# A change to a kernel

A Trainium2 kernel in Tile for eight cores. Each change is traced through the code before it is run; then its result is given, and at the end why.

## The inputs

From the reference program:

~~~python
kernel_name = 'mk_prb_d1_jaxref_r4_4ef713'
_drawn_inputs = setup_float32
def setup_float32(seed: int=0):
    np.random.seed(seed)
    _w = jnp.asarray
    def _L0_attn_setup():
        import jax, jax.numpy as jnp
        import numpy as np
        H = 1024
        D = H // 4
        key = jax.random.key(0)
        k1, k2, k3, k4, k5 = jax.random.split(key, 5)
        x = jax.random.normal(k1, (4, 1024, H), dtype=jnp.float32)
        s_in = 1.0 / np.sqrt(H)
        Wqkv = jax.random.normal(k2, (H, 3 * D), dtype=jnp.float32) * s_in
        bqkv = jax.random.normal(k3, (3 * D,), dtype=jnp.float32) * 0.01
        Wo = jax.random.normal(k4, (D, H), dtype=jnp.float32) * (1.0 / np.sqrt(D))
        bo = jax.random.normal(k5, (H,), dtype=jnp.float32) * 0.01
        return {'x': x, 'Wqkv': Wqkv, 'bqkv': bqkv, 'Wo': Wo, 'bo': bo}
    _L0_attn_in = _L0_attn_setup()
    def _L0_ffn_setup():
        import jax, jax.numpy as jnp
        import numpy as np
        HIDDEN = 1024
        INTER = 2752
        def _ternary_quantize(w):
            scale = jnp.mean(jnp.abs(w))
            return jnp.clip(jnp.round(w / scale), -1.0, 1.0) * scale
        key = jax.random.key(0)
        kx, kg, ku, kd = jax.random.split(key, 4)
        x = jax.random.normal(kx, (2, 512, HIDDEN), dtype=jnp.float32)
        w_gate = _ternary_quantize(jax.random.normal(kg, (INTER, HIDDEN), dtype=jnp.float32) * 0.02)
        w_up = _ternary_quantize(jax.random.normal(ku, (INTER, HIDDEN), dtype=jnp.float32) * 0.02)
        w_down = _ternary_quantize(jax.random.normal(kd, (HIDDEN, INTER), dtype=jnp.float32) * 0.02)
        return {'x': x, 'w_gate': w_gate, 'w_up': w_up, 'w_down': w_down}
    _L0_ffn_in = _L0_ffn_setup()
    _d = {'L0_attn_x': _L0_attn_in['x'], 'L0_attn_Wqkv': _L0_attn_in['Wqkv'], 'L0_attn_bqkv': _L0_attn_in['bqkv'], 'L0_attn_Wo': _L0_attn_in['Wo'], 'L0_attn_bo': _L0_attn_in['bo'], 'L0_ffn_w_gate': _L0_ffn_in['w_gate'], 'L0_ffn_w_up': _L0_ffn_in['w_up'], 'L0_ffn_w_down': _L0_ffn_in['w_down']}
    _x0 = _d['L0_attn_x']
    _d['L0_attn_x'] = jax.random.normal(jax.random.fold_in(jax.random.key(0), 1), (4, 512, 1024), dtype=_x0.dtype)
    del _x0
    return _d
def setup_float32(seed=0):
    import zlib
    import numpy as np
    out = dict(_drawn_inputs(seed))
    spreads = {}
    factors = {'L0_attn_bqkv': 5.074, 'L0_attn_bo': 5.771}
    for name, (base, spread) in spreads.items():
        noise = np.random.default_rng([zlib.crc32(name.encode()), seed]).standard_normal(out[name].shape)
        drawn = base * np.exp(spread * noise) if base else spread * noise
        out[name] = jnp.asarray(drawn.astype(out[name].dtype))
    for name, factor in factors.items():
        out[name] = (out[name] * factor).astype(out[name].dtype)
    return out
def setup_inputs():
    return {k: jnp.asarray(v).astype(jnp.bfloat16) for k, v in setup_float32(0).items()}
~~~

## The kernel

This version passes the check below.

~~~python
from contextlib import ExitStack
from concourse import bass, mybir
from concourse.masks import make_identity
from concourse.libnrt import PhysicalAddress, get_dma_mask_from_physical, logical_to_physical_core_id
BF16 = mybir.dt.bfloat16
F32 = mybir.dt.float32
I8 = mybir.dt.int8
I32 = mybir.dt.int32
ALU = mybir.AluOpType
ACTF = mybir.ActivationFunctionType
AX = mybir.AxisListType
TH = 0.5 - 2.0**-17
B, S, C, D, I = 4, 512, 1024, 256, 2752
IH = I // 2
HH = C // 2
NCH = 11
GROUPS = [[0, 3, 6, 9], [1, 4, 7, 8], [2, 5, 10]]
STEPS = [(0, 0), (1, 0), (0, 1), (0, 2), (0, 3), (1, 1), (1, 2), (1, 3), (2, 2), (2, 0), (2, 1)]
ORDER = GROUPS[0] + GROUPS[1] + [GROUPS[2][place] for _, place in STEPS[8:]]
ROWS = [128 if m < NCH - 1 else 96 for m in range(NCH)]
PIECES = [(0, 0, 512), (1, 0, 512), (2, 0, 256), (2, 256, 256), *((3, c, 128) for c in range(0, 512, 128))]
def input_shard_spec():
    return {
        "L0_attn_x": (("core_a", "core_b"), "hbm", None),
        "L0_ffn_w_gate": ("hbm", None),
        "L0_ffn_w_up": ("hbm", None),
        "L0_ffn_w_down": (("core_a", "core_b", "hbm"), None),
    }
def chip_core(arm, rank):
    logical = arm.logical - arm.logical % 8 + rank
    return PhysicalAddress.from_phys(logical_to_physical_core_id(logical, arm.node_id_4), node_id=arm.node_id_4)
def kernel(tc, ins, outs):
    nc = tc.nc
    x = ins["L0_attn_x"]
    wqkv = ins["L0_attn_Wqkv"]
    bqkv = ins["L0_attn_bqkv"]
    wo = ins["L0_attn_Wo"]
    bo = ins["L0_attn_bo"]
    wg = ins["L0_ffn_w_gate"]
    wu = ins["L0_ffn_w_up"]
    wd = ins["L0_ffn_w_down"]
    out = outs[0]
    ET = mybir.EngineType
    with ExitStack() as es:
        const = es.enter_context(tc.sbuf_pool(name="const", bufs=1))
        work = es.enter_context(tc.sbuf_pool(name="work", bufs=2))
        small = es.enter_context(tc.sbuf_pool(name="small", bufs=4))
        mps = es.enter_context(tc.psum_pool(name="mps", bufs=6))
        fps = es.enter_context(tc.psum_pool(name="fps", bufs=2))
        def bank(dtype=F32, pool=mps):
            return pool.tile([128, S] if dtype == F32 else [128, 8, 128], dtype, name="mm")
        x_sb = const.tile([128, 2, C], BF16, name="x_sb")
        for t, q, cols in ((0, nc.sync, slice(0, HH)), (0, nc.scalar, slice(HH, C)), (1, nc.scalar, slice(0, C))):
            q.dma_start(out=x_sb[:, t, cols], in_=x[0, t * 128 : (t + 1) * 128, cols])
        pid_sp = nc.sync.partition_id()
        par_sp, slot_sp, last_sp = pid_sp % 2, pid_sp // 2, pid_sp // 6
        zeros = const.tile([128, S], BF16, name="zeros")
        with tc.manual_schedule(engines={ET.PE, ET.DVE, ET.Activation}):
            nc.vector.memset(zeros[:], 0.0)
            pid_pe = nc.tensor.partition_id()
            par_pe = pid_pe % 2
            pid_act = nc.scalar.partition_id()
            par_act, slot_act, half_act = pid_act % 2, pid_act // 2, pid_act // 2 % 2
            pid_dve = nc.vector.partition_id()
            par_dve, slot_dve = pid_dve % 2, pid_dve // 2
            spare = [const.tile([128, 2], F32, name=f"spare{i}") for i in range(2)]
            nc.vector.memset(spare[0][:, bass.ds(par_dve, 1)], 0.0)
            eps = const.tile([128, 1], F32, name="eps")
            nc.vector.memset(eps[:], 1e-5)
            nc.scalar.activation(out=spare[1][:, bass.ds(par_act, 1)], in_=eps[:], func=ACTF.Sqrt)
            first = [bank(pool=fps) for _ in range(2)]
            nc.tensor.matmul(
                first[0][:, 0:256], lhsT=zeros[:, 0:128], rhs=zeros[:, bass.ds(par_pe * 256, 256)], start=True, stop=True
            )
        wT = [const.tile([128, 4, 2, 8 - g // 2 * 2, 128], BF16, name=f"wT{g}") for g in range(3)]
        def weights(g, place, k):
            if g == 2 and k > 5:
                place, k = 3, place * 2 + k - 6
            return wT[g][:, place, :, k, :]
        wdT = [const.tile([128, 4, 4, NCH, 32], BF16, name=f"wdT{h}") for h in range(2)]
        tail = const.tile([128, 2, S], BF16, name="tail")
        x_own = const.tile([128, 8, 256], BF16, name="x_own")
        xnT = const.tile([128, 2, 8, 256], BF16, name="xnT")
        kvb = const.tile([128, 2, 4, 256], BF16, name="kvb")
        qT = const.tile([128, 2, 256], BF16, name="qT")
        oT = const.tile([128, 2, 2, 256], BF16, name="oT")
        pT = const.tile([128, 4, 256], BF16, name="pT")
        iq_own = const.tile([128, NCH, S], BF16, name="iq_own")
        iq_oth = const.tile([128, NCH, S], BF16, name="iq_oth")
        wo_sb = const.tile([128, 2, C], BF16, name="wo_sb")
        res = const.tile([128, 4, HH], F32, name="res")
        xh = const.tile([128, 2, 8, 128], BF16, name="xh")
        bo_b = const.tile([128, C], BF16, name="bo_b")
        ident = const.tile([128, 128], BF16, name="ident")
        bq6 = const.tile([6, 128], BF16, name="bq6")
        bq = const.tile([128, 6], F32, name="bq")
        with tc.sbuf_pool(name="early", bufs=1) as early:
            wqkv_sb = early.tile([128, 8, 3 * D], BF16, name="wqkv_sb")
            wnat = [early.tile([128, 2, C - g // 2 * 256], BF16, name=f"wnat{g}") for g in range(3)]
            dump = early.tile([128, C], BF16, name="dump")
            wdn = early.tile([128, 22 * 128], BF16, name="wdn")
            wd32 = [early.tile([128, 4, NCH, 32], BF16, name=f"wd32{h}") for h in range(2)]
            def load_w(g):
                row = nc.s_assert_within(
                    slot_sp * 384 + g * 128 - (0, last_sp * 256)[g], 0, IH - 128,
                    skip_runtime_bounds_check_because="last_sp moves slot 3 back",
                )
                return [
                    nc.sync.dma_start(out=wnat[g][:, j, :], in_=w[bass.ds(row, 128), :])
                    for j, w in enumerate((wg, wu))
                ]
            def load_shared_w():
                starts = [i * 384 + 256 + i // 2 * 224 for i in range(4)]
                held = []
                for i in range(3):
                    row = nc.s_assert_within(
                        slot_sp * 384 + 256 + pid_sp // 4 * 224 + last_sp * (starts[i] - starts[3]), 0, IH - 128,
                        skip_runtime_bounds_check_because="slot 3 takes the rows of slot i",
                    )
                    col = nc.s_assert_within(
                        last_sp * (768 - i * 256) + i * 256, 0, C - 256,
                        skip_runtime_bounds_check_because="last_sp is 0 or 1",
                    )
                    for j, w in enumerate((wg, wu)):
                        held.append(
                            nc.sync.dma_start(
                                out=wnat[2][:, j, i * 256 : (i + 1) * 256], in_=w[bass.ds(row, 128), bass.ds(col, 256)]
                            )
                        )
                return held
            def load_qkv(k0):
                return nc.sync.dma_start(
                    out=wqkv_sb[:, k0 : k0 + 2, :],
                    in_=wqkv[k0 * 128 : (k0 + 2) * 128, :].rearrange("(k p) f -> p k f", p=128),
                )
            load_w(0)
            load_w(1)
            nc.sync.dma_start(out=bq6[:], in_=bqkv[:].rearrange("(c p) -> c p", p=128))
            for k0 in range(0, 8, 2):
                load_qkv(k0)
            loads = load_shared_w()
            late_loads = [
                *(
                    nc.sync.dma_start(out=wdn[:, to : to + n], in_=wd[:, bass.ds(half * IH + frm, n)])
                    for to, half, frm, n in (
                        (0, par_sp, 0, IH),
                        (IH, 1 - par_sp, 1280, 96),
                        (1472, 1 - par_sp, 1312, 64),
                        (1536, 1 - par_sp, 0, 1280),
                    )
                ),
                nc.sync.dma_start(out=wo_sb[:], in_=wo[:, :].rearrange("(k p) f -> p k f", p=128)),
                nc.sync.dma_start(out=bo_b[:], in_=bo[:].partition_broadcast(128)),
            ]
            make_identity(nc, ident[:])
            es1 = ExitStack()
            cc = es1.enter_context(
                tc.collective(
                    replica_groups=[list(range(8))],
                    shared_outs=[w[:] for w in wT] + [w[:] for w in wdT] + [xnT[:], kvb[:], oT[:], xh[:], iq_oth[:], tail[:]],
                    sems=16,
                )
            )
            s_near, s_far, s_iq, s_wd = cc.sems[0:2], cc.sems[2:4], cc.sems[4:8], cc.sems[8:10]
            s_c, s_xn, s_kv, s_o, s_xh, s_sent = cc.sems[10:16]
            sent = [0]
            def pair_send(pairs, sem):
                for arm in tc.SwitchCoreId([ET.Pool], n=128):
                    peer = PhysicalAddress(arm.pa.node_id, arm.pa.rid, arm.pa.pnc ^ 1)
                    for dst, src in pairs(arm.pa.pnc & 1):
                        cc.remote_dma(
                            dst, src, remote_sem=sem, pid=peer.pnc, routing_id=peer.rid,
                            dma_engine_mask=get_dma_mask_from_physical(arm.pa.phys, peer.phys), local_sem=s_sent,
                        )
                sent[0] += 16 * len(pairs(0))
            def share_near(g):
                for arm in tc.SwitchCoreId([ET.Pool], n=512):
                    near = chip_core(arm, arm.logical % 8 ^ 2)
                    cc.remote_dma(
                        wT[g][:, 1], wT[g][:, 0], remote_sem=s_near[g], pid=near.pnc, routing_id=near.rid,
                        dma_engine_mask=get_dma_mask_from_physical(arm.pa.phys, near.phys), local_sem=s_sent,
                    )
                sent[0] += 16
            def share_far(g):
                for arm in tc.SwitchCoreId([ET.Pool], n=512):
                    far = [chip_core(arm, arm.logical % 8 ^ d) for d in (4, 6)]
                    cc.remote_dma_fused(
                        [
                            bass.RemoteDMATransfer(
                                dma_engine_mask=get_dma_mask_from_physical(arm.pa.phys, far[0].phys),
                                src=bass.Src(wT[g][:, 0]),
                                dsts=[
                                    bass.Dst(wT[g][:, 2 + i], rid=to.rid, pnc=to.pnc, write_sem=s_far[g].sem)
                                    for i, to in enumerate(far)
                                ],
                            )
                        ],
                        local_sem=s_sent,
                    )
                sent[0] += 8
            def share(piece, sem):
                for arm in tc.SwitchCoreId([ET.Pool], n=512):
                    rank = arm.logical % 8
                    ap = piece(rank // 2)
                    near, *far = (chip_core(arm, rank ^ d) for d in (2, 4, 6))
                    far_mask = get_dma_mask_from_physical(arm.pa.phys, far[0].phys)
                    near_mask = get_dma_mask_from_physical(arm.pa.phys, near.phys) & ~far_mask
                    cc.remote_dma_fused(
                        [
                            bass.RemoteDMATransfer(
                                dma_engine_mask=mask, src=bass.Src(ap),
                                dsts=[bass.Dst(ap, rid=to.rid, pnc=to.pnc, write_sem=sem.sem) for to in group],
                            )
                            for mask, group in ((near_mask, [near]), (far_mask, far))
                        ],
                        local_sem=s_sent,
                    )
                sent[0] += 16
            def transpose_only(g, j):
                ps = bank(BF16)
                for k in range(8):
                    nc.tensor.transpose(ps[:, k, :], wnat[g][:, j, k * 128 : (k + 1) * 128], ident[:])
                return ps
            def place_w(g, j, ps, eng):
                copy = {"act": nc.scalar.copy, "dve": nc.vector.tensor_copy}[eng]
                return copy(out=wT[g][:, 0, j, :, :], in_=ps[:])
            def transpose_shared_w():
                for j in range(2):
                    ps = bank(BF16)
                    for k in range(6):
                        nc.tensor.transpose(ps[:, k, :], wnat[2][:, j, k * 128 : (k + 1) * 128], ident[:])
                    nc.vector.tensor_copy(
                        out=wT[2][:, bass.ds(slot_dve, 1), j, :, :].rearrange("p o a b -> p (o a) b"), in_=ps[:, 0:6, :]
                    )
            def half_moments(t, g, st):
                nc.vector.bn_stats(out=st[:, g, :], in_=x_sb[:, t, g * HH : (g + 1) * HH])
            def moments(st):
                mv = small.tile([128, 2], F32, name="mv")
                nc.vector.bn_aggr(out=mv[:], in_=st[:])
                return mv
            def deviation(mv):
                sd = small.tile([128, 1], F32, name="sd")
                nc.scalar.activation(out=sd[:], in_=mv[:, 1:2], func=ACTF.Sqrt, bias=eps[:])
                return sd
            def inverse(sd):
                rs = small.tile([128, 1], F32, name="rs")
                nc.vector.reciprocal(out=rs[:], in_=sd[:])
                return rs
            def normalize(t, mv, rs):
                xn = work.tile([128, C], BF16, name="xn")
                nc.vector.tensor_scalar(
                    out=xn[:], in0=x_sb[:, t, :],
                    scalar1=mv[:, 0:1], scalar2=rs[:], op0=ALU.subtract, op1=ALU.mult,
                )
                return xn
            def transpose_x(xn):
                ps = bank(BF16)
                for k in range(8):
                    nc.tensor.transpose(ps[:, k, :], xn[:, k * 128 : (k + 1) * 128], ident[:])
                return ps
            def place_x(t, ps, copy):
                copy(out=x_own[:, :, t * 128 : (t + 1) * 128], in_=ps[:])
            def first_block(j, lo, hi):
                out_ = first[j][:].rearrange("p (a b) -> p a b", a=2)[:, bass.ds(par_pe, 1), lo:hi]
                for k in range(8):
                    nc.tensor.matmul(
                        out_.rearrange("p o b -> p (o b)"), lhsT=wT[0][:, 0, j, k, :], rhs=x_own[:, k, lo:hi],
                        start=k == 0, stop=k == 7,
                    )
            def first_block_rest(j):
                out_ = first[j][:].rearrange("p (a b) -> p a b", a=2)[:, bass.ds(1 - par_pe, 1), :]
                for k in range(8):
                    nc.tensor.matmul(
                        out_, lhsT=wT[0][:, 0, j, k, :], rhs=xnT[:, bass.ds(1 - par_pe, 1), k, :],
                        start=k == 0, stop=k == 7,
                    )
            with tc.manual_schedule(engines={ET.PE, ET.DVE, ET.Activation}):
                def keep_warm(n):
                    for _ in range(n):
                        nc.tensor.matmul(first[0][:], lhsT=zeros[:, 0:128], rhs=zeros[:], start=True, stop=True)
                keep_warm(6)
                st = [small.tile([128, 2, 6], F32, name="st") for _ in range(2)]
                half_moments(0, 0, st[0])
                half_moments(0, 1, st[0])
                mv0 = moments(st[0])
                sd0 = deviation(mv0)
                half_moments(1, 0, st[1])
                rs0 = inverse(sd0)
                half_moments(1, 1, st[1])
                xn0 = normalize(0, mv0, rs0)
                mv1 = moments(st[1])
                sd1 = deviation(mv1)
                xn1 = normalize(1, mv1, inverse(sd1))
                w0 = [transpose_only(0, j) for j in range(2)]
                place_w(0, 0, w0[0], "act")
                ps0 = transpose_x(xn0)
                w1 = [transpose_only(1, 0)]
                ps1 = transpose_x(xn1)
                w1.append(transpose_only(1, 1))
                place_w(0, 1, w0[1], "dve")
                place_x(0, ps0, nc.scalar.copy)
                place_x(1, ps1, nc.vector.tensor_copy)
                place_w(1, 0, w1[0], "dve")
                bq_ps = bank(BF16)[:, 0, :]
                nc.tensor.transpose(bq_ps[:, 0:6], bq6[:], ident[0:6, 0:6])
                for j in range(2):
                    first_block(j, 0, 128)
                evac = place_w(1, 1, w1[1], "dve")
                for j in range(2):
                    first_block(j, 128, 256)
                nc.vector.tensor_copy(out=bq[:], in_=bq_ps[:, 0:6])
                nc.vector.tensor_copy(
                    out=xnT[:, bass.ds(par_dve, 1), :, :].rearrange("p o a b -> p (o a) b"), in_=x_own[:]
                )
            def hold_back(held, done):
                for ld in held:
                    tc.add_manual_dep(
                        ld.ins, done.ins.name,
                        mybir.DependencyInfo(mybir.DependencyClass.Sync, mybir.DependencyReason.DATA),
                        reason="behind the first exchanges",
                    )
            hold_back(loads, evac)
            share_near(0)
            pair_send(lambda par: [(xnT[:, par], x_own[:])], s_xn)
            share_far(0)
            es.enter_context(tc.manual_schedule(engines={ET.PE}))
            acc = [bank() for _ in range(6)]
            def project(k, f):
                nc.tensor.matmul(
                    acc[f][:, 0:256], lhsT=wqkv_sb[:, k, f * 128 : (f + 1) * 128],
                    rhs=x_own[:, k, :], start=k == 0, stop=k == 7,
                )
            def keys_values(k):
                for f in (2, 3):
                    project(k, f)
                for t in range(2):
                    nc.tensor.matmul(
                        acc[4 + t][:, 0:D], lhsT=x_own[:, k, t * 128 : (t + 1) * 128],
                        rhs=wqkv_sb[:, k, 2 * D : 3 * D], start=k == 0, stop=k == 7,
                    )
            def queries(k):
                for f in (0, 1):
                    project(k, f)
            for part in (keys_values, queries):
                for k in range(8):
                    part(k)
            for f in range(2):
                nc.scalar.activation(
                    out=kvb[:, bass.ds(par_act, 1), f, :].rearrange("p o b -> p (o b)"),
                    in_=acc[2 + f][:, 0:256], func=ACTF.Identity, bias=bq[:, 2 + f : 3 + f],
                )
            for t in range(2):
                kv_done = nc.scalar.copy(
                    out=kvb[:, bass.ds(par_act, 1), 2 + t, :].rearrange("p o b -> p (o b)"), in_=acc[4 + t][:, 0:D]
                )
            for f in range(2):
                nc.vector.tensor_scalar(
                    out=qT[:, f, :], in0=acc[f][:, 0:256], scalar1=bq[:, f : f + 1], scalar2=None, op0=ALU.add
                )
            hold_back(late_loads, kv_done)
            cc.wait_inc(s_xn, 16, acquire=[xnT[:]])
            pair_send(lambda par: [(kvb[:, par], kvb[:, par])], s_kv)
            share_near(1)
            share_far(1)
            cc.wait_inc(s_kv, 16, acquire=[kvb[:]])
            def behind(later, sooner):
                tc.add_manual_dep(
                    later.ins, sooner.ins.name,
                    mybir.DependencyInfo(mybir.DependencyClass.NoSync, mybir.DependencyReason.DATA),
                    reason="in the order of need",
                )
            def transpose_wd(h, sooner):
                done = nc.vector.transpose(
                    out=wd32[h][:],
                    in_=wdn[:, h * NCH * 128 : (h + 1) * NCH * 128].rearrange("p (k b j) -> p b k j", b=4, j=32),
                )
                behind(done, sooner)
                for q in range(4):
                    for b in range(4):
                        nc.sync.dma_start(
                            out=wdT[h][32 * b : 32 * (b + 1), bass.ds(slot_sp, 1), q, :, :].rearrange(
                                "p o k i -> p (o k i)"
                            ),
                            in_=wd32[h][32 * q : 32 * (q + 1), b, :, :].rearrange("p k i -> p (k i)"),
                        )
            def scores(qt):
                sp = bank()
                for f in range(2):
                    nc.tensor.matmul(
                        sp[:].rearrange("p (a b) -> p a b", a=2), lhsT=qT[:, f, qt * 128 : (qt + 1) * 128],
                        rhs=kvb[:, :, f, :], start=f == 0, stop=f == 1,
                    )
                mx = small.tile([128, 1], F32, name="mx")
                nc.vector.reduce_max(out=mx[:], in_=sp[:], axis=AX.X)
                nm = small.tile([128, 1], F32, name="nm")
                nc.vector.tensor_scalar(out=nm[:], in0=mx[:], scalar1=-1.0 / 16.0, scalar2=None, op0=ALU.mult)
                pe_ = work.tile([128, S], F32, name="y")
                sm = small.tile([128, 1], F32, name="sm")
                nc.scalar.activation(
                    out=pe_[:], in_=sp[:], func=ACTF.Exp, bias=nm[:], scale=1.0 / 16.0, accum_out=sm[:]
                )
                ri = small.tile([128, 1], F32, name="ri")
                nc.vector.reciprocal(out=ri[:], in_=sm[:])
                pn = work.tile([128, S], BF16, name="pn")
                nc.vector.tensor_scalar(out=pn[:], in0=pe_[:], scalar1=ri[:], scalar2=None, op0=ALU.mult)
                return pn
            def transpose_p(qt, pn):
                ps = bank(BF16)
                for k in range(4):
                    nc.tensor.transpose(ps[:, k, :], pn[:, k * 128 : (k + 1) * 128], ident[:])
                return nc.vector.tensor_copy(out=pT[:, :, qt * 128 : (qt + 1) * 128], in_=ps[:, 0:4, :])
            def mix_values():
                for f in range(2):
                    op = bank()
                    for k in range(4):
                        nc.tensor.matmul(
                            op[:, 0:256], lhsT=kvb[:, k // 2, 2 + k % 2, f * 128 : (f + 1) * 128], rhs=pT[:, k, :],
                            start=k == 0, stop=k == 3,
                        )
                    nc.scalar.activation(
                        out=oT[:, bass.ds(par_act, 1), f, :].rearrange("p a q -> p (a q)"),
                        in_=op[:, 0:256], func=ACTF.Identity, bias=bq[:, 4 + f : 5 + f],
                    )
            waves = {4: (0, 4), 7: (4, 8), 9: (8, 10), 10: (10, 11)}
            def quantized(gate, up):
                n, free = gate.shape[0], list(gate.shape[1:])
                def tile_(dtype, name):
                    tl = work.tile([128, S], dtype, name=name)
                    if len(free) == 1:
                        return tl[0:n, 0 : free[0]]
                    return tl[0:n, 0 : free[0] * free[1]].rearrange("p (a b) -> p a b", a=free[0])
                sg, y, a, s, q8 = (tile_(F32, "sg"), tile_(F32, "y"), tile_(F32, "a"), tile_(F32, "s"), tile_(I8, "q8"))
                nc.scalar.activation(out=sg, in_=gate, func=ACTF.Silu, scale=1.0 / 128.0)
                nc.vector.tensor_tensor(out=y, in0=up, in1=sg, op=ALU.mult)
                nc.vector.tensor_scalar(out=a, in0=y, scalar1=TH, scalar2=0.0, op0=ALU.add, op1=ALU.min)
                nc.vector.scalar_tensor_tensor(out=s, in0=y, scalar=-TH, in1=a, op0=ALU.add, op1=ALU.max)
                nc.vector.tensor_scalar(out=q8, in0=s, scalar1=127.0, scalar2=-128.0, op0=ALU.min, op1=ALU.max)
                return q8
            short = {}
            def gate_up_short(p):
                g, slot = STEPS[p]
                n = ROWS[ORDER[p]]
                for h in range(2):
                    gu = bank()[:, 0 : 4 * n].rearrange("p (t j i) -> p t j i", t=2, j=2)
                    for t in range(2):
                        for k in range(8):
                            nc.tensor.matmul(
                                gu[:, t, :, :], lhsT=xnT[:, h, k, t * 128 : (t + 1) * 128],
                                rhs=weights(g, slot, k)[:, :, 128 - n :], start=k == 0, stop=k == 7,
                            )
                    q8 = quantized(gu[:, :, 0, :], gu[:, :, 1, :])
                    short[h] = work.tile([128, 2, n], BF16, name=f"short{h}")
                    nc.scalar.activation(out=short[h][:], in_=q8, func=ACTF.Copy, scale=128.0)
            def place_short(p):
                n = ROWS[ORDER[p]]
                ps = bank(BF16)
                for t in range(4):
                    nc.tensor.transpose(ps[0:n, t, :], short[t // 2][:, t % 2, :], ident[:])
                nc.vector.tensor_copy(
                    out=tail[0:n, 0, :].rearrange("p (a b) -> p a b", a=4), in_=ps[0:n, 0:4, :]
                )
            def gate_up(p, after=None):
                g, slot = STEPS[p]
                n = ROWS[ORDER[p]] if g == 2 else 128
                if p == 0:
                    gp, up = first
                    first_block_rest(0)
                    first_block_rest(1)
                else:
                    gp, up = (bank(pool=(mps, fps)[p % 2 == 0]) for _ in range(2))
                for j, p_ in enumerate((gp, up)):
                    for k in range(8 if p else 0):
                        nc.tensor.matmul(
                            p_[0:n, :].rearrange("p (a b) -> p a b", a=2), lhsT=weights(g, slot, k)[:, j, 128 - n :],
                            rhs=xnT[:, :, k, :], start=k == 0, stop=k == 7,
                        )
                if after:
                    after()
                q8 = quantized(gp[0:n, :], up[0:n, :])
                low, high = half_act, pid_act // 4
                flip = (1 - high if slot & 2 else high) * 2 + (1 - low if slot & 1 else low)
                pos = p if g == 2 else flip + g * 4
                nc.scalar.activation(
                    out=iq_own[0:n, bass.ds(pos, 1), :].rearrange("p o s -> p (o s)"), in_=q8, func=ACTF.Copy,
                    scale=128.0,
                )
                exchange(p)
            def exchange(p):
                if p in waves:
                    lo, hi = waves[p]
                    sem = s_iq[list(waves).index(p)]
                    whole = [q for q in range(lo, hi) if ROWS[ORDER[q]] == 128]
                    here = slice(whole[0], whole[-1] + 1)
                    pieces, there = [(iq_oth[:, here, :], iq_own[:, here, :])], [iq_oth[:, here, :]]
                    if len(whole) < hi - lo:
                        pieces += [
                            (tail[96:128, 0, :], tail[0:32, 0, :]),
                            (tail[0:64, 1, :], tail[32:96, 0, :]),
                            (tail[64:128, 1, :], tail[32:96, 0, :]),
                        ]
                        there += [tail[96:128, 0, :], tail[:, 1, :]]
                    pair_send(lambda par, pieces=pieces: pieces, sem)
                    cc.wait_inc(sem, 16 * len(pieces), acquire=there)
            gate_up(0)
            gate_up(1)
            pn = [scores(qt) for qt in range(2)]
            x_blocks = x_sb[:].rearrange("p t (s two c) -> p (t s) two c", two=2, c=128)
            x_peer = const.tile([128, 8, 128], BF16, name="x_peer")
            peer_x = nc.vector.tensor_copy(
                out=x_peer[:].rearrange("p n (o c) -> p n o c", o=1), in_=x_blocks[:, :, bass.ds(1 - par_dve, 1), :]
            )
            pair_send(lambda par: [(xh[:, par], x_peer[:])], s_xh)
            own_x = nc.vector.tensor_copy(
                out=xh[:, bass.ds(par_dve, 1)].rearrange("p o n c -> p n o c"), in_=x_blocks[:, :, bass.ds(par_dve, 1), :]
            )
            for copied in (peer_x, own_x):
                behind(copied, evac)
            cc.wait_inc(s_xh, 16, acquire=[xh[:]])
            transpose_shared_w()
            share(lambda slot: wT[2][:, slot], s_c)
            cc.wait_inc(s_c, 24, acquire=[wT[2][:]])
            for g in range(2):
                cc.wait_inc(s_near[g], 16, acquire=[wT[g][:, 1]])
                cc.wait_inc(s_far[g], 16, acquire=[wT[g][:, 2:4]])
            placed_p = []
            gate_up(2, lambda: placed_p.extend(transpose_p(qt, pn[qt]) for qt in range(2)))
            for h in range(2):
                transpose_wd(h, placed_p[-1])
                share(lambda slot: wdT[h][:, slot], s_wd[h])
                cc.wait_inc(s_wd[h], 24, acquire=[wdT[h][:]])
            gate_up(3, mix_values)
            pair_send(lambda par: [(oT[:, par], oT[:, par])], s_o)
            cc.wait_inc(s_o, 16, acquire=[oT[:]])
        for p in range(4, NCH):
            if ROWS[ORDER[p]] < 128:
                gate_up_short(p)
                continue
            gate_up(p, (lambda: place_short(p - 1)) if ROWS[ORDER[p - 1]] < 128 else None)
        cc.wait_inc(
            s_sent, sent[0], block_collective=True,
            acquire_for_writing=[w[:] for w in wT] + [w[:] for w in wdT] + [xnT[:], x_own[:], kvb[:], oT[:], x_peer[:], iq_own[:], tail[0:96, 0, :]],
        )
        es1.close()
        for t in range(4):
            xb = work.tile([128, HH], F32, name="sg")
            nc.vector.tensor_tensor(
                out=xb[:].rearrange("p (s c) -> p s c", s=4), in0=xh[:, t // 2, t % 2 * 4 : t % 2 * 4 + 4, :],
                in1=bo_b[:].rearrange("p (s two c) -> p s two c", two=2, c=128)[:, :, bass.ds(par_dve, 1), :].rearrange(
                    "p s o c -> p s (o c)"
                ),
                op=ALU.add,
            )
            ap = bank()
            for k in range(2):
                nc.tensor.matmul(
                    ap[:].rearrange("p (s c) -> p s c", s=4),
                    lhsT=oT[:, t // 2, k, (t % 2) * 128 : (t % 2 + 1) * 128],
                    rhs=wo_sb[:, k, :].rearrange("p (s two c) -> p s two c", two=2, c=128)[
                        :, :, bass.ds(par_pe, 1), :
                    ].rearrange("p s o c -> p s (o c)"),
                    start=k == 0, stop=k == 1,
                )
            nc.vector.tensor_tensor(out=res[:, t, :], in0=ap[:], in1=xb[:], op=ALU.add)
        late = es.enter_context(tc.sbuf_pool(name="late", bufs=1))
        gath = [late.tile([128, 4, w // 128, 2, 128], BF16, name=f"gath{i}") for i, (_, _, w) in enumerate(PIECES)]
        co = es.enter_context(
            tc.collective(
                replica_groups=[list(range(8))], shared_outs=[g[:] for g in gath], sems=len(PIECES) + 1
            )
        )
        dps = {}
        def add(i, lhsT, wd_rows, block):
            t, c0, w = PIECES[i]
            if i not in dps:
                dps[i] = [bank(pool=mps if i < 6 else fps), 0]
            nc.tensor.matmul(
                dps[i][0][:, 0:w].rearrange("p (a b) -> p a b", b=32), lhsT=lhsT[:, t * 128 : (t + 1) * 128],
                rhs=wdT[block // NCH][wd_rows].rearrange("p s q k i -> p (s q) k i")[
                    :, c0 // 32 : (c0 + w) // 32, block % NCH, :
                ],
                start=dps[i][1] == 0, stop=dps[i][1] == 21,
            )
            dps[i][1] += 1
        def down(i, half, places):
            for p in places:
                add(i, (iq_own, iq_oth)[half][:, p, :], slice(0, 128), half * 12 + ORDER[p])
        def down_tail(i):
            add(i, tail[:, 0, :], slice(0, 128), 10)
        def down_halves():
            for i in range(len(PIECES)):
                rows = slice(64 * (i % 2), 64 * (i % 2 + 1))
                add(i, tail[rows, 1, :], rows, 11)
        def finish(i):
            t, c0, w = PIECES[i]
            gt = gath[i]
            y = dps[i][0]
            c = work.tile([128, S], F32, name="a")
            nc.vector.tensor_scalar(out=c[:, 0:w], in0=y[:, 0:w], scalar1=-TH, scalar2=TH, op0=ALU.max, op1=ALU.min)
            q = work.tile([128, S], I32, name="s")
            nc.vector.scalar_tensor_tensor(
                out=q[:, 0:w], in0=y[:, 0:w], scalar=-128.0, in1=c[:, 0:w], op0=ALU.max, op1=ALU.subtract
            )
            fin = gt[:, 0, :, 0, :]
            q, r = (ap.rearrange("p (s c) -> p s c", c=128) for ap in (q[:, 0:w], res[:, t, c0 : c0 + w]))
            nc.vector.scalar_tensor_tensor(out=fin, in0=q, scalar=127.0, in1=r, op0=ALU.min, op1=ALU.add)
            sem = co.sems[i]
            for arm in tc.SwitchCoreId([ET.Pool], n=512):
                rank = arm.logical % 8
                root = chip_core(arm, 0)
                incs = [get_dma_mask_from_physical(chip_core(arm, r).phys, root.phys) for r in range(8)]
                if rank:
                    for s_ in range(w // 128):
                        co.remote_dma(
                            gt[:, rank // 2, s_, rank % 2, :], fin[:, s_, :], remote_sem=sem, pid=root.pnc,
                            routing_id=root.rid, dma_engine_mask=incs[rank], local_sem=co.sems[-1],
                        )
                    if i == len(PIECES) - 1:
                        co.wait_inc(
                            co.sems[-1], 4 * HH // 128 * incs[rank].bit_count(),
                            acquire_for_writing=[g[:, 0, :, 0, :] for g in gath], block_collective=True,
                        )
                else:
                    co.wait_entry_barrier(synchronizes=[gt[:, 0, :, 1, :], gt[:, 1:]])
                    co.wait_inc(sem, w // 128 * sum(k.bit_count() for k in incs[1:]), acquire=[gt[:]])
            with tc.If(pid_sp == 0):
                nc.sync.dma_start(
                    out=out[:, t * 128 : (t + 1) * 128, 2 * c0 : 2 * (c0 + w)].rearrange("b p c -> p b c"),
                    in_=gt[:].rearrange("p b s two c -> p b (s two c)"),
                )
        whole = [p for p in range(NCH) if ROWS[ORDER[p]] == 128]
        down(0, 0, whole[:-1])
        down(1, 0, whole[:-1])
        down(0, 0, whole[-1:])
        down(0, 1, whole[:-1])
        down_tail(0)
        down_halves()
        down(0, 1, whole[-1:])
        finish(0)
        down(1, 0, whole[-1:])
        down_tail(1)
        down(1, 1, whole)
        finish(1)
        for i in range(2, len(PIECES)):
            down(i, 0, whole)
            down(i, 1, whole)
            down_tail(i)
            finish(i)
~~~

## The check

Each version is built for the chip and then run in the instruction-level simulator with its race detector on. The run must end, and the outputs must be finite and agree with the reference within bounds. A version can fail by a data race, a semaphore race, a deadlock, NaN or inf, wrong values, a read of memory that it has not written, or a refusal by the build. The simulator fills memory that was never written with NaN and refuses most reads of bytes that still belong to an earlier tile. Tile gives a tile its slot at its first write; tiles of one tag take their slots in the order in which the code first writes them, while other ready work may be reordered; a deadlock over slots is found when the kernel is built.

## Change 1, to the kernel above

~~~diff
--- before.py
+++ after.py
@@ -72,11 +72,20 @@
             nc.tensor.matmul(
                 first[0][:, 0:256], lhsT=zeros[:, 0:128], rhs=zeros[:, bass.ds(par_pe * 256, 256)], start=True, stop=True
             )
-        wT = [const.tile([128, 4, 2, 8 - g // 2 * 2, 128], BF16, name=f"wT{g}") for g in range(3)]
-        def weights(g, place, k):
-            if g == 2 and k > 5:
+        wT = [const.tile([128, 4, 2, 8, 128], BF16, name=f"wT{g}") for g in range(2)]
+        wT.append(const.tile([128, 4, 4, 2, 6, 32], BF16, name="wT2"))
+        wT2 = const.tile([128, 2, 2, 8, 128], BF16, name="wT2_whole")
+        def shared_weights(place, k, n):
+            if k > 5:
                 place, k = 3, place * 2 + k - 6
-            return wT[g][:, place, :, k, :]
+            return wT[2][:, place, 4 - n // 32 :, :, k, :]
+        def gather_whole(place):
+            for j in range(2):
+                for k0, n, owner, at in ((0, 6, place, 0), (6, 2, 3, place * 2)):
+                    nc.scalar.copy(
+                        out=wT2[:, place, j, k0 : k0 + n, :].rearrange("p k (q i) -> p k q i", i=32),
+                        in_=wT[2][:, owner, :, j, at : at + n, :].rearrange("p q k i -> p k q i"),
+                    )
         wdT = [const.tile([128, 4, 4, NCH, 32], BF16, name=f"wdT{h}") for h in range(2)]
         tail = const.tile([128, 2, S], BF16, name="tail")
         x_own = const.tile([128, 8, 256], BF16, name="x_own")
@@ -99,6 +108,7 @@
             wnat = [early.tile([128, 2, C - g // 2 * 256], BF16, name=f"wnat{g}") for g in range(3)]
             dump = early.tile([128, C], BF16, name="dump")
             wdn = early.tile([128, 22 * 128], BF16, name="wdn")
+            w32 = early.tile([128, 4, 2, 6, 32], BF16, name="w32")
             wd32 = [early.tile([128, 4, NCH, 32], BF16, name=f"wd32{h}") for h in range(2)]
             def load_w(g):
                 row = nc.s_assert_within(
@@ -224,14 +234,22 @@
             def place_w(g, j, ps, eng):
                 copy = {"act": nc.scalar.copy, "dve": nc.vector.tensor_copy}[eng]
                 return copy(out=wT[g][:, 0, j, :, :], in_=ps[:])
+            def place_blocks(to, src):
+                for q in range(4):
+                    for b in range(4):
+                        there, here = slice(32 * b, 32 * (b + 1)), slice(32 * q, 32 * (q + 1))
+                        o = to[there, bass.ds(slot_sp, 1), q]
+                        pat = "j k i" if len(o.shape) == 5 else "k i"
+                        nc.sync.dma_start(
+                            out=o.rearrange(f"p o {pat} -> p (o {pat})"),
+                            in_=src[here, b].rearrange(f"p {pat} -> p ({pat})"),
+                        )
             def transpose_shared_w():
                 for j in range(2):
-                    ps = bank(BF16)
-                    for k in range(6):
-                        nc.tensor.transpose(ps[:, k, :], wnat[2][:, j, k * 128 : (k + 1) * 128], ident[:])
-                    nc.vector.tensor_copy(
-                        out=wT[2][:, bass.ds(slot_dve, 1), j, :, :].rearrange("p o a b -> p (o a) b"), in_=ps[:, 0:6, :]
-                    )
+                    nc.vector.transpose(
+                        out=w32[:, :, j], in_=wnat[2][:, j, :].rearrange("p (k b e) -> p b k e", b=4, e=32)
+                    )
+                place_blocks(wT[2], w32)
             def half_moments(t, g, st):
                 nc.vector.bn_stats(out=st[:, g, :], in_=x_sb[:, t, g * HH : (g + 1) * HH])
             def moments(st):
@@ -375,14 +393,7 @@
                     in_=wdn[:, h * NCH * 128 : (h + 1) * NCH * 128].rearrange("p (k b j) -> p b k j", b=4, j=32),
                 )
                 behind(done, sooner)
-                for q in range(4):
-                    for b in range(4):
-                        nc.sync.dma_start(
-                            out=wdT[h][32 * b : 32 * (b + 1), bass.ds(slot_sp, 1), q, :, :].rearrange(
-                                "p o k i -> p (o k i)"
-                            ),
-                            in_=wd32[h][32 * q : 32 * (q + 1), b, :, :].rearrange("p k i -> p (k i)"),
-                        )
+                place_blocks(wdT[h], wd32[h])
             def scores(qt):
                 sp = bank()
                 for f in range(2):
@@ -445,8 +456,10 @@
                     for t in range(2):
                         for k in range(8):
                             nc.tensor.matmul(
-                                gu[:, t, :, :], lhsT=xnT[:, h, k, t * 128 : (t + 1) * 128],
-                                rhs=weights(g, slot, k)[:, :, 128 - n :], start=k == 0, stop=k == 7,
+                                gu[:, t, :, :].rearrange("p j (q i) -> p j q i", i=32),
+                                lhsT=xnT[:, h, k, t * 128 : (t + 1) * 128],
+                                rhs=shared_weights(slot, k, n).rearrange("p q j i -> p j q i"),
+                                start=k == 0, stop=k == 7,
                             )
                     q8 = quantized(gu[:, :, 0, :], gu[:, :, 1, :])
                     short[h] = work.tile([128, 2, n], BF16, name=f"short{h}")
@@ -471,7 +484,8 @@
                 for j, p_ in enumerate((gp, up)):
                     for k in range(8 if p else 0):
                         nc.tensor.matmul(
-                            p_[0:n, :].rearrange("p (a b) -> p a b", a=2), lhsT=weights(g, slot, k)[:, j, 128 - n :],
+                            p_[0:n, :].rearrange("p (a b) -> p a b", a=2),
+                            lhsT=(wT2 if g == 2 else wT[g])[:, slot, j, k, :],
                             rhs=xnT[:, :, k, :], start=k == 0, stop=k == 7,
                         )
                 if after:
@@ -532,6 +546,8 @@
             pair_send(lambda par: [(oT[:, par], oT[:, par])], s_o)
             cc.wait_inc(s_o, 16, acquire=[oT[:]])
         for p in range(4, NCH):
+            if p in (6, 7):
+                gather_whole(p - 6)
             if ROWS[ORDER[p]] < 128:
                 gate_up_short(p)
                 continue
~~~

### Trace

**Step 1. The diff, hunk by hunk.**
- `wT` keeps two `[128,4,2,8,128]` tiles. `wT[2]` becomes `[128,4,4,2,6,32]`. New const tile `wT2` is `[128,2,2,8,128]`. `weights` gives way to `shared_weights`, and `gather_whole` is added (four ACT copies per place).
- `early` gains `w32 [128,4,2,6,32]`.
- `place_blocks` issues 16 SP DMAs. `transpose_shared_w` uses two DVE transposes in place of twelve PE transposes, two PSUM banks and two DVE copies.
- `transpose_wd` calls `place_blocks`.
- `gate_up_short` takes its moving operand from `shared_weights`.
- `gate_up` takes its stationary operand from `wT2` for g=2.
- The p loop calls `gather_whole(0)` at p=6 and `gather_whole(1)` at p=7.

**Step 2. DVE transpose layout.** `wnat[2][:, j, :]` has 768 columns, which is 6·4·32. Input and output are both `[128,4,6,32]`. The Trainium skill says the DVE transposes independent 32×32 blocks, so partition 32q+e of `w32[b,j,k,i]` gets row 32q+i, column 128k+32b+e. The output steps 384 elements over b, and k with i is one run of 192. Every write lies inside `w32`: the last is b=3, j=1, at 3·384+192+191 = 1535 of 1536. Source and result are both bf16 in SBUF.

**Step 3. Does `place_blocks` put the blocks on the right partitions?** `to[there, ds(slot), q]` with q=0, b=0 writes partitions 0–31 from partitions 0–31. With q=1, b=2 it writes partitions 64–95 from 32–63. The last trip is 96–127 to 96–127. Destination partition 32b+e at `[slot,q,j,k,i]` then holds row 32q+i, column 128k+32b+e. For `wT[2]`, `o` is `[32,1,2,6,32]`, five dimensions, so `"j k i"` is chosen and both sides have 384 elements. For `wdT` it is `[32,1,11,32]`, four dimensions, so `"k i"` with 352 elements, the text that was removed. Partition moves sit in dim 0 only.

**Step 4. Reads of the shared part in the short step.** STEPS[8] is (2,2) and ORDER[8]=10, so n=96 and `4 - n // 32` is 1. Slot 2 starts at 2·384+256+224 = 1248, so chunk 10 (from 1280) starts at its row 32, which is q=1. For k=0, owner 2 and k 0; for k=5, owner 2 and k 5; for k=6 and 7, owner 3 and k 4 and 5. Slot 3 loads column 768 for each i at offset 256i, so these are slot 2's last two blocks. `rhs` becomes `[128,2,3,32]` with steps 192, 384, 1, and the output has the same shape over 192 contiguous fp32. The bank uses 384 of 512 columns. The t=0 group ends before the t=1 group starts, so the second `start` spoils no open sum. Three free dimensions fit the 4-D operand form.

**Step 5. Is `wT2` full before it is read?** `gather_whole(0)` writes k 0–5 from owner 0 and k 6–7 from owner 3 at 0–1, for j=0 and 1. `gather_whole(1)` uses owner 1 and owner 3 at 2–3. Steps 9 and 10 are (2,0) and (2,1), with chunks 2 and 5, n=128. They read only places 0 and 1, all eight k. Input `p q k i -> p k q i` and output `p k (q i)` agree as `[128,n,4,32]`. No gap remains.

**Step 6. Exchange order.** Could `share` send before the SP DMAs land? It reads `wT[2][:, slot]`, a region written by traced DMAs, so Tile gives it waits on them. Each piece is 4·2·6·32·2 = 3072 B per partition, contiguous, as large as before. `s_c` still gets 8 (near) + 16 (two far destinations) = 24 if the masks are as in the unchanged helper; the helper is untouched. The gathers come after `acquire=[wT[2][:]]`, and the PE reads `wT2` through a normal tile dependency. Final `acquire_for_writing` still covers every `wT`, and `wT2` is local.

**Step 7. SP queue and PSUM slots.** The new 16 DMAs wait on two DVE transposes, which wait on `loads`, which wait on `evac`. None of these waits on `s_c`, so no loop forms across cores. The late loads wait on `kv_done`, earlier than the share. Two PSUM allocations and their PE transposes are removed; the DVE copies that waited on them go as well. The other `mps` tiles keep their order, so pressure falls.

**Step 8. SBUF space, in bytes per partition.** The growth is 8192 (`wT2`) + 3072 (`w32`) = 11264.
- Const: `x_sb` 4096, `zeros` 1024, `wT` 16384·2+12288 = 45056, `wT2` 8192, `wdT` 22528, `tail` 2048, `x_own` 4096, `xnT` 8192, `kvb` 4096, `qT` 1024, `oT` 2048, `pT` 2048, iq pair 22528, `wo_sb` 4096, `res` 8192, `xh` 4096, `bo_b` 2048, `ident` and `bq6` 512, `x_peer` 2048, small ones about 128. Sum 148096.
- Work: 2·(5·2048+1024+512+2·384) = 25088. Small: about 1152.
- Early: 12288 + 11264 + `dump` 2048 + 5632 + 5632 + 3072 = 39936.

The total is 214272 against about 208 KiB (212992), an excess of 1280 or so if everything counts at once.

**Step 9. Does everything count at once?** `dump` is never written or read in the printed code. A tile gets its slot at its first write, so `dump` takes none, and the total drops to 212224, which is a few hundred below the limit. Further, `res` (8192) and `wT2` (8192) are first written after `early` has closed, where slots given at first write need not coexist with `early`'s 37888. `late` is 4·2·128·2/128·2048 = 32768, smaller than `early`. The space closes by the first-write rule, narrowly if const is reserved whole. A build that reserves `dump` too would refuse the kernel; the allocator's code is not printed.

**Step 10. Weighing.** Layout, indices, exchange and order all trace cleanly. The riskiest new access is `gather_whole` on slots filled by peers, closed by `cc.wait_inc(s_c, 24, acquire=[wT[2][:]])`. The one remaining doubt is the tight SBUF total, a build refusal if it fails. A pass is the likelier result.

Verdict before the run: it passes the check (chance of passing: 68 in 100).

### Result

The version was refused by the build.

~~~text
ValueError: Not enough space for pool "early" with 39 kb per partition, max_allocated=0 in MemoryType.SB. There was 37.59375 kb per partition left
Pool allocated at kernel.py:141
~~~

## Trying a fix

The pool `early` asks for 39 kb per partition, and 37.59375 kb, or 38496 bytes, is left beside the other pools. Its tiles sum to `wqkv_sb` 12288, `wnat` 11264, `dump` 2048, `wdn` 5632, `wd32` 5632 and `w32` 3072 bytes: 39936, exactly 39 kb. So the pool's size counts `dump`, which no printed line writes or reads; step 9 of the trace left it out. The change set the refusal off twice: `w32` adds 3 kb to `early`, and the const tile `wT2` takes 8 kb from what is left. A repair has to free at least 1440 bytes. Both new tiles are needed, so the unused `dump` is the one to remove; it frees 2048.

~~~diff
--- before.py
+++ after.py
@@ -107,5 +107,4 @@
             wqkv_sb = early.tile([128, 8, 3 * D], BF16, name="wqkv_sb")
             wnat = [early.tile([128, 2, C - g // 2 * 256], BF16, name=f"wnat{g}") for g in range(3)]
-            dump = early.tile([128, C], BF16, name="dump")
             wdn = early.tile([128, 22 * 128], BF16, name="wdn")
             w32 = early.tile([128, 4, 2, 6, 32], BF16, name="w32")
~~~

Without `dump`, `early` needs 37888 bytes, 37 kb, against 38496 left, so 608 bytes stay free. The pool `late`, opened after `early` has closed, needs 32768. No instruction names `dump`, so removing it brings no new ordering or data risk. What remains is a fault that the refusal hid, in the strided DVE transpose, the 16 SP copies or the four-dimensional operands of `gather_whole` and the short step; their indices trace correctly. Chance of passing: 87 in 100.

The patched version passed the check.

The run confirms that the program builds without `dump` and passes the check; the patched version was not run on a chip. The patch cures the fault: the request shrinks below the space left, and no order changes. The words "set the refusal off twice" above are wrong: the two new tiles bring it about only together. With `w32` alone `early` would need 39936 bytes of 46688, and with `wT2` alone 36864 of 38496. It gives up nothing of the change, since no printed line uses `dump`. Another place, untested, is `wT2`: its first use comes after `early` closes, so a pool opened there could hold it.

## Why change 1 failed

The deciding rule comes from the message, matched with the tile shapes: a pool is sized from every tile declared in it, used or not. Before the change the same `dump` was declared and did no harm: "early" needed only 36864 bytes, and without `wT2` 46688 would have been left.

On a chip. The build refuses this version, so no program exists and nothing reaches a chip.

The trace in hindsight. Step 8 summed the printed tiles to "an excess of 1280"; the message's shortfall is 1440, and the other 160 bytes are not accounted for by the printed lines. Step 9 then argued the excess away: "A tile gets its slot at its first write, so `dump` takes none". That turns a rule about when a tile takes its slot into one about how large a pool is, with nothing to show it.

The second escape in step 9, that `res` and `wT2` "need not coexist with" `early`, fails too. The space left agrees, within those 160 bytes, with all of "const" being reserved, these two tiles included.

The step did name the refusal as the alternative, and step 10 called it the remaining doubt, but the forecast went the other way. The layout, index and exchange steps (2 to 7) fit the pass of the patched version, which shares those lines.

To carry over. When a change adds tiles to a nearly full SBUF, sum what each open pool reserves: for every tag, `bufs` times its largest declared tile. Include tiles that no line uses and tiles first written late. First-write slot assignment does not shrink the space a pool reserves.
